# A change to a kernel

A Trainium2 kernel in raw Bass. Each change is traced through the code before it is run; then its result is given, and at the end why.

## The inputs

From the reference program:

~~~python
kernel_name = 'mk_conv_attn_hybrid_d4_conv_nchw512_r4_b388df'
~~~

The reference program's inputs, by name, type and shape:

~~~text
x: float32 [16, 128, 16, 16]
L0_conv_wq_r: float32 [128]
L0_conv_wv_r: float32 [64, 128]
L0_conv_w_up: float32 [128, 64]
L0_conv_wq_l: float32 [64, 128]
L0_conv_wv_l: float32 [64, 128]
L1_conv_W_fc: float32 [384, 128]
L1_conv_b_fc: float32 [384]
L1_conv_W_last: float32 [128, 128]
L1_conv_b_last: float32 [128]
L2_attn_Wq: float32 [128, 128]
L2_attn_Wk: float32 [128, 128]
L2_attn_Wv: float32 [128, 128]
L2_attn_Wo: float32 [128, 128]
L2_ffn_gate_weight: float32 [16, 128]
L2_ffn_w1: float32 [16, 512, 128]
L2_ffn_w2: float32 [16, 128, 512]
L3_attn_Wq: float32 [128, 128]
L3_attn_Wk: float32 [128, 128]
L3_attn_Wv: float32 [128, 128]
L3_attn_Wo: float32 [128, 128]
L3_attn_bo: float32 [128]
L3_ffn_Ws: float32 [128, 8]
L3_ffn_bs: float32 [8]
L3_ffn_W1: float32 [8, 128, 512]
L3_ffn_b1: float32 [8, 512]
L3_ffn_W2: float32 [8, 512, 128]
L3_ffn_b2: float32 [8, 128]
~~~

## The kernel

This version passes the check below. Parts that the changes do not touch are left out, as marked.

~~~python
import concourse.bass as bass
from concourse import mybir
from contextlib import ExitStack, contextmanager
FP32 = mybir.dt.float32
FP32R = mybir.dt.float32r
BF16 = mybir.dt.bfloat16
INT32 = mybir.dt.int32
UINT32 = mybir.dt.uint32
ALU = mybir.AluOpType
ACT = mybir.ActivationFunctionType
AX = mybir.AxisListType
C = 128
IMAGES, N = 16, 256
TOKENS = IMAGES * N
TILES = TOKENS // 128
H, D = 8, 16
# ... lines 17 to 19 left out
F = 512
# ... lines 21 to 24 left out
MASKED = -1e30
# ... lines 26 to 30 left out
def stage(nc, name):
    taken = []
    with ExitStack() as ctx:
        def sb(n, shape, dt=FP32):
            return ctx.enter_context(nc.sbuf_tensor(f"{name}_{n}", shape, dt))
        def sem(n):
            taken.append(ctx.enter_context(nc.semaphore(f"{name}_{n}")))
            return taken[-1]
        yield sb, sem
        with nc.Block() as block:
            @block.gpsimd
            def _(pool):
                for s in taken:
                    pool.sem_clear(s)
# ... lines 45 to 51 left out
def spatial_gate(nc, x, x_in, w, xf, tokens, consts, ps):
    with stage(nc, "gate") as (sb, sem):
# ... lines 54 to 56 left out
        mean, dev, square, spread, rstd, peak, total, pooled, gate, summed, vw, halves = (
            small[:, i, :] for i in range(12))
        group_mean = sb("group_mean", [128, IMAGES])
        prob = sb("prob", [128, 2, 2, N])
        weighted = sb("weighted", [128, 2, 2, N])
        wq_wide = sb("wq_wide", [128, 128])
        v_wide = sb("v_wide", [128, 4, 128])
        turned = sb("turned", [128, 3, 128])
# ... lines 65 to 83 left out
        prob_ready = sem("prob_ready")
# ... lines 85 to 97 left out
        tokens_ready = sem("tokens_ready")
        chained = sem("chained")
        with nc.Block() as block:
# ... lines 101 to 131 left out
                nc.tensor.transpose(ps[0:C2, 4, 0:IMAGES], q_small[:], consts["ident"][0:IMAGES, 0:IMAGES])\
# ... lines 133 to 194 left out
            def _(pool):
# ... lines 196 to 201 left out
                for m in range(IMAGES // 2):
# ... lines 203 to 206 left out
                    nc.gpsimd.tensor_tensor(out[:, m % 2, :], gated[:, m % 2].rearrange("p a n -> p (a n)"),
                                            x[:, 2 * m:2 * m + 2, :].rearrange("p b n -> p (b n)"),
                                            ALU.add).then_inc(out_ready, 1)
            @block.vector
            def _(dve):
# ... lines 212 to 216 left out
                nc.vector.tensor_copy(wq_wide[:], w["wq_r"][:, 0:1].to_broadcast([128, 128])).then_inc(weights_ready, 1)
# ... lines 218 to 221 left out
                last.then_inc(stats_ready, 1)
# ... lines 223 to 227 left out
                last.then_inc(mean_ready, 1)
# ... lines 229 to 238 left out
                nc.vector.tensor_tensor(spread, spread, square, ALU.add).then_inc(spread_ready, 1)
                dve.wait_ge(grouped, 2)
                nc.vector.tensor_scalar(dev, ps[:, 0, 0:IMAGES], 1.0 / N, GN_EPS, ALU.mult,
                                        ALU.add).then_inc(var_ready, 1)
                dve.wait_ge(std_ready, 1)
                link(nc.vector.reciprocal(rstd, square))
                for b in range(IMAGES):
                    nc.vector.tensor_scalar(xn[:, b, :], x[:, b, :], group_mean[:, b:b + 1], rstd[:, b:b + 1],
                                            ALU.subtract, ALU.mult).then_inc(xn_ready, 1)
                for m in range(IMAGES // 2 + 2):
                    if m < IMAGES // 2:
                        dve.wait_ge(logits_ready, m + 1)
                        nc.vector.tensor_reduce(out=peak[:, 2 * m:2 * m + 2],
                                                in_=ps[:, 1 + m % 2, :].rearrange("p (b n) -> p b n", b=2),
                                                axis=AX.X, op=ALU.max, negate=True).then_inc(peak_ready, 1)
                    if m >= 2:
                        dve.wait_ge(weighted_ready, m - 1)
                        nc.vector.tensor_reduce(out=pooled[:, 2 * m - 4:2 * m - 2], in_=weighted[:, (m - 2) % 2],
                                                axis=AX.X, op=ALU.add).then_inc(pooled_part, 1)
                dve.wait_ge(prob_ready, IMAGES // 2)
                dve.wait_ge(pooled_part, IMAGES // 2)
                link(nc.vector.reciprocal(peak, total))
                nc.vector.tensor_tensor(pooled, pooled, peak, ALU.mult).then_inc(pooled_ready, 1)
# ... lines 262 to 265 left out
                nc.vector.tensor_tensor(summed, summed, gate, ALU.mult).then_inc(small_on_dve, 1)
                dve.wait_ge(small_on_pe, 3)
                nc.vector.tensor_reduce(out=q_one[:, 0:1], in_=ps[0:IMAGES, 3, 0:C2], axis=AX.X, op=ALU.max,
                                        negate=True).then_inc(small_on_dve, 1)
                dve.wait_ge(small_on_act, 2)
                link(nc.vector.reciprocal(q_one[:, 2:3], q_one[:, 1:2]))
                nc.vector.tensor_scalar(q_small[:], q_exp[:], q_one[:, 2:3], None, ALU.mult).then_inc(small_on_dve, 1)
# ... lines 273 to 283 left out
                for m in range(IMAGES // 2):
# ... lines 285 to 287 left out
                    for a in range(2):
                        b = 2 * m + a
                        last = nc.vector.scalar_tensor_tensor(out=gated[:, m % 2, a, :], in0=xn[:, b, :],
                                                              scalar=gate[:, b:b + 1], in1=place[:, m % 2, a, :],
                                                              op0=ALU.mult, op1=ALU.mult)
                    last.then_inc(gated_ready, 1)
# ... lines 294 to 299 stand in the diff
              "linear": None}[mode]
    blocks = {"softmax": [(0, 0, 256, 0), (1, 0, 256, 256)], "window": [(0, 0, 192, 0), (1, 128, 128, 192)],
              "linear": [(0, 0, 256, 0), (1, 128, 128, 256)]}[mode]
    WIDE = sum(m for _, _, m, _ in blocks)
    ROOM = 384 if mode == "window" else WIDE
    LAG = 6
    with stage(nc, mode) as (sb, sem):
        xs = sb("xs", [128, 2, N])
        full = None if softmax else sb("full", [128, 2, N])
        high = sb("high", [128, 2, 2, N], FP32R)
        low = sb("low", [128, 2, 2, N], FP32R)
        stack = sb("stack", [128, 2, 8, N], FP32R)
        vaug = sb("vaug", [128, 2, 2, H, 32])
        prob = sb("prob", [128, H, ROOM])
        heads = sb("heads", [128, 2, 2, 128])
        recip = sb("recip", [128, 2, 2, 4])
        normed = sb("normed", [128, 2, 2, 4, 16])
        normedT = sb("normedT", [128, 2, 128])
        if softmax:
            negmax = sb("negmax", [128, 2, 2, 4])
            parts = sb("parts", [128, 2, 2, 2, 64], FP32R)
            maxT = sb("maxT", [128, 2, N], FP32R)
        xs_ready = [sem(f"xs_ready{u}") for u in range(2)]
        qk_projected = sem("qk_projected")
# ... lines 324 to 326 left out
        spread = sem("spread")
        query_stacks = sem("query_stacks")
        key_stacks = sem("key_stacks")
        v_projected = sem("v_projected")
        vaug_ready = sem("vaug_ready")
        zeros_set = sem("zeros_set")
        bias_added = sem("bias_added")
        scored = sem("scored")
        max_ready = sem("max_ready")
        high_max = sem("high_max")
        parts_ready = sem("parts_ready")
        max_turned = sem("max_turned")
        maxT_ready = sem("maxT_ready")
        key_scored = sem("key_scored")
        prob_ready = sem("prob_ready")
        causal_kept = sem("causal_kept")
        masked = sem("masked")
        weighted = sem("weighted")
        heads_ready = sem("heads_ready")
        heads_turned = sem("heads_turned")
        recip_ready = sem("recip_ready")
        normed_ready = sem("normed_ready")
        normed_turned = sem("normed_turned")
        normedT_ready = sem("normedT_ready")
        out_projected = sem("out_projected")
        tokens_ready = sem("tokens_ready")
        SCORE, KEY_SCORE, HEADS, MISC = 2, 4, 6, 7
        VALUES, OUTPUT = (MISC, MISC) if softmax else (2, 3)
# ... lines 355 to 385 left out
        def runs(n):
            return not isinstance(n, int) or 0 <= n < IMAGES
# ... lines 388 to 437 left out
                def project(n, u):
                    if after(n, 1):
                        pe.wait_ge(query_stacks, 2 * n)
                    for i in range(2):
                        mm = nc.tensor.matmul(ps[:, u, i * N:(i + 1) * N], w["qk"][:, i, :],
                                              src[:, bass.ds(n * N, N)],
                                              start=True, stop=True)
                    mm.then_inc(qk_projected, 1)
# ... lines 446 to 556 left out
                def turn_normed(n):
                    pe.wait_ge(normed_ready, 2 * n + 2)
                    for a in range(2):
                        mm = nc.tensor.transpose(ps[:, MISC, a * 128:(a + 1) * 128],
                                                 normed[:, a].rearrange("p g h d -> p (g h d)"), ident[:])
                    mm.then_inc(normed_turned, 1)
                def project_out(n):
                    pe.wait_ge(normedT_ready, n + 1)
                    if not softmax and after(n, 1):
                        pe.wait_ge(tokens_ready, n)
                    for a in range(2):
                        mm = nc.tensor.matmul(ps[:, OUTPUT, a * 128:(a + 1) * 128], normedT[:, a, :], w["o"][:],
                                              start=True, stop=True)
                    mm.then_inc(out_projected, 1)
# ... lines 571 to 630 left out
                def take_max(n, g):
                    act.wait_ge(max_turned, 2 * n + g + 1)
                    if after(n, 1):
                        act.wait_ge(key_scored, 8 * n + 4 * g - 4)
                    nc.scalar.activation(maxT[:, g, :], ps[:, SCORE + max_bank[g], 0:N],
                                         ACT.Copy).then_inc(maxT_ready, 1)
                def exponential(n, u, k):
                    act.wait_ge(key_scored, 8 * n + k + 1)
                    if after(n, 1):
                        act.wait_ge(weighted, 2 * n + k // 4 - 1)
                    nc.scalar.activation(prob[:, k, 0:WIDE], ps[:, KEY_SCORE + k % 2, 0:WIDE],
                                         ACT.Exp).then_inc(prob_ready, 1)
                def take_heads(n):
                    act.wait_ge(weighted, 2 * n + 2)
                    if after(n, 1):
                        act.wait_ge(heads_turned, n)
                    nc.scalar.activation(heads[:].rearrange("p g a n -> p (g a n)"), ps[:, HEADS, :],
                                         ACT.Copy).then_inc(heads_ready, 1)
                def take_normed(n):
                    act.wait_ge(normed_turned, n + 1)
                    if after(n, 1):
                        act.wait_ge(out_projected, n)
                    nc.scalar.activation(normedT[:].rearrange("p a n -> p (a n)"), ps[:, MISC, 0:N],
                                         ACT.Copy).then_inc(normedT_ready, 1)
# ... lines 655 to 775 left out
                def add_out(n):
                    dve.wait_ge(out_projected, n + 1)
                    if o_bias is not None and not after(n, 1):
                        dve.wait_ge(bias_added, TILES // 8)
                    at = tokens[:, bass.ds(2 * n, 2), :]
                    nc.vector.tensor_tensor(at, at, ps[:, OUTPUT, 0:N].rearrange("p (a c) -> p a c", a=2),
                                            ALU.add).then_inc(tokens_ready, 1)
# ... lines 783 to 810 left out
def layer_norm(nc, name, tokens, normed, xf, ident, ps, gate=None):
    CHUNK = 8 if gate is None else 4
# ... lines 813 to 817 left out
        turned_sb = sb("turned", [128, 2, CHUNK * 128]) if gate is not None else None
# ... lines 819 to 853 left out
                def normalise(c):
                    dve.wait_ge(scale_ready, c + 1)
                    for t in range(c * CHUNK, (c + 1) * CHUNK, 2):
                        last = nc.vector.tensor_scalar(normed[:, t, :], tokens[:, t, :], mean[:, t:t + 1],
                                                       rstd[:, t:t + 1], ALU.subtract, ALU.mult)
                    last.then_inc(dve_normed, 1)
# ... lines 860 to 939 left out
        first = sb("first", [128, TILES])
# ... lines 941 to 946 left out
        width = slots.shape[1]
# ... lines 948 to 962 left out
            def _(pe):
                pe.wait_ge(chosen_ready, 1)
                flat = select[:].rearrange("p t e -> p (t e)")
                nc.tensor.matmul(ps[:, 0, 0:TILES * experts], consts["before"][:], flat, start=True,
                                 stop=True).then_inc(counted, 1)
                nc.tensor.matmul(ps[:, 1, 0:TILES * experts], consts["ones"][:], flat, start=True,
                                 stop=True).then_inc(counted, 1)
                if beside:
                    beside_tensor(pe)
            @block.scalar
            def _(act):
                act.wait_ge(gap_ready, 1)
                if taken == 2:
                    nc.scalar.activation(first[:], first[:], ACT.Exp).then_inc(exp_ready, 1)
                else:
                    nc.scalar.activation(scratch[:].rearrange("p t e -> p (t e)"),
                                         scratch[:].rearrange("p t e -> p (t e)"), ACT.Exp).then_inc(exp_ready, 1)
                if beside:
                    beside_scalar(act)
            @block.sync
            def _(sp):
                sp.wait_ge(zero_set, 2 if width > C else 1)
                for i in range(tiles // 4):
                    sp.dma_start(slots[512 * i:512 * i + 512, :].rearrange("(a p) c -> p a c", p=128), zero[:])\
                        .then_inc(cleared, 16)
                sp.wait_ge(cleared, tiles // 4 * 16)
# ... lines 989 to 1104 left out
        at = s * 128 if isinstance(s, int) else sp.snap(s * 128)
# ... lines 1106 to 1135 left out
        mm = nc.tensor.matmul(ps[:, bank + r % 2, c * 128:(c + 1) * 128], own[:, r % ring, c * 128:(c + 1) * 128],
                              xT[:, r % 4, :], start=True, stop=True)
    mm.then_inc(up_done, 1)
def expert_sums(nc, slots, tile_expert, w1T, partial, consts, ps):
    with stage(nc, "sums") as (sb, sem):
# ... lines 1141 to 1145 left out
        turned, xT_ready, own_ready, up_done, hidden_ready, summed = (
            sem(n) for n in ("turned", "xT_ready", "own_ready", "up_done", "hidden_ready", "summed"))
        TURN, UP = 0, 2
# ... lines 1149 to 1152 left out
            def _(sp):
                load_slots(sp, slots, xs, loaded, turned, S2)
# ... lines 1155 to 1197 left out
def mix_means(nc, partial, tile_choice, w2, inverse, weight, tokens, consts, ps):
    PARTS = TILES * E2 // 128
    PER = 128 // E2
# ... lines 1201 to 1204 left out
        spread = sb("spread", [128, PER, C])
# ... lines 1206 to 1210 left out
        turned, weightT_ready, means_ready, means_turned, spread_ready, mixed, added, chained = (
            sem(n) for n in ("turned", "weightT_ready", "means_ready", "means_turned", "spread_ready", "mixed",
                             "added", "chained"))
# ... lines 1214 to 1222 left out
                    mm = nc.tensor.transpose(ps[0:S2, 1, c * 128:(c + 1) * 128], partial[:, :, c], consts["ident"][:])
# ... lines 1224 to 1247 left out
            def _(act):
                act.wait_ge(turned, 1)
                nc.scalar.activation(weightT[:].rearrange("p g t -> p (g t)"), ps[:, 0, :],
                                     ACT.Copy).then_inc(weightT_ready, 1)
                act.wait_ge(partial_turned, 1)
                nc.scalar.activation(partial_high[:], ps[0:S2, 1, :], ACT.Copy).then_inc(high_ready, 1)
# ... lines 1254 to 1282 left out
def expert_outputs(nc, slots, outputs, tile_expert, experts, b1_rows, consts, ps):
    with stage(nc, "expert") as (sb, sem):
# ... lines 1285 to 1289 left out
        before = sb("before", [128, 2, F])
# ... lines 1291 to 1296 left out
        turned, xT_ready, own_ready, up_done, before_ready, hidden_ready, down_done, y_ready = (
            sem(n) for n in ("turned", "xT_ready", "own_ready", "up_done", "before_ready", "hidden_ready",
                             "down_done", "y_ready"))
        TURN, UP, DOWN, BIAS = 0, 2, 4, 6
        def inside(s):
            return not isinstance(s, int) or s < S3
        with nc.Block() as block:
            @block.sync
            def _(sp):
                load_slots(sp, slots, xs, loaded, before_ready, S3)
# ... lines 1307 to 1330 left out
                nc.tensor.transpose(ps[:, BIAS, 0:E3 * FC], b1_rows[:], consts["ident"][0:E3 * FC, 0:E3 * FC])\
# ... lines 1332 to 1358 left out
            def _(dve):
# ... lines 1360 to 1372 left out
                def step(s, r):
# ... lines 1374 to 1383 left out
                    nc.vector.tensor_tensor(before[:, r % 2, :].rearrange("p (c n) -> p c n", c=FC),
                                            ps[:, UP + r % 2, :].rearrange("p (c n) -> p c n", c=FC),
                                            own[:, r, at_b1:at_b2, None]
                                            .to_broadcast([128, FC, 128]), ALU.add).then_inc(before_ready, 1)
# ... lines 1388 to 1392 left out
def add_outputs(nc, outputs, weight, tokens, gathered, out_dram, consts, ps):
    with stage(nc, "last") as (sb, sem):
        result = sb("result", [128, 8, 512])
        arrived = [sem(f"arrived{g}") for g in range(8)]
        scaled, added, turned, taken, stored = (sem(n) for n in ("scaled", "added", "turned", "taken", "stored"))
        with nc.Block() as block:
            @block.vector
            def _(dve):
                for g in range(8):
                    at = slice(4 * g, 4 * g + 4)
                    dve.wait_ge(arrived[g], 16)
                    nc.vector.tensor_tensor(gathered[:, at, :], gathered[:, at, :],
                                            weight[:, at, None].to_broadcast([128, 4, C]), ALU.mult).then_inc(scaled, 1)
                    dve.wait_ge(scaled, g + 1)
                    nc.vector.tensor_tensor(tokens[:, at, :], tokens[:, at, :], gathered[:, at, :],
                                            ALU.add).then_inc(added, 1)
            @block.tensor
            def _(pe):
                for g in range(8):
                    pe.wait_ge(added, g + 1)
                    if g >= 2:
                        pe.wait_ge(taken, g - 1)
                    for a in range(4):
                        mm = nc.tensor.transpose(ps[:, g % 2, a * 128:(a + 1) * 128], tokens[:, 4 * g + a, :],
                                                 consts["ident"][:])
                    mm.then_inc(turned, 1)
            @block.scalar
            def _(act):
                for g in range(8):
                    act.wait_ge(turned, g + 1)
                    nc.scalar.activation(result[:, g, :], ps[:, g % 2, :], ACT.Copy).then_inc(taken, 1)
# ... lines 1424 to 1436 left out
def build(nc, a, out):
    with ExitStack() as ctx:
        def sb(name, shape, dt=FP32, into=ctx):
            return into.enter_context(nc.sbuf_tensor(name, shape, dt))
        def sem(name):
            return ctx.enter_context(nc.semaphore(name))
        ps = ctx.enter_context(nc.psum_tensor("ps", [128, 8, 512], FP32))
        tokens = sb("tokens", [128, TILES, C])
        xf = sb("xf", [128, TOKENS])
        rows = sb("rows", [128, TILES, C + 1])
        normed = rows[:, :, 0:C]
        const_all = sb("const_all", [128, sum(width for width in CONSTS.values())])
        consts, at = {}, 0
        for k, width in CONSTS.items():
            consts[k] = const_all[:, at:at + width]
# ... lines 1452 to 1458 stand in the diff
        w = {k: sb(f"w_{k}", shape) for k, (_, shape) in first.items()}
        wqk = [sb(f"wqk{i}", [C, 2, 128]) for i in range(3)]
        wv = [sb(f"wv{i}", [C, 128]) for i in range(3)]
        wo = [sb(f"wo{i}", [128, C]) for i in range(3)]
        q_bias = sb("q_bias", [128, 2])
        v_bias = sb("v_bias", [128, 128])
        o_bias = sb("o_bias", [128, 2, C])
# ... lines 1466 to 1468 left out
        position = sb("position", [128, K2, TILES], UINT32)
# ... lines 1470 to 1475 left out
        slots = nc.dram_tensor("slots", (S2 * 128, C), FP32, kind="Internal").ap()
# ... lines 1477 to 1482 left out
        experts2 = ctx.enter_context(ExitStack())
        w1_raw = sb("w1_raw", [128, E2 * FC, C], into=experts2)
        w2 = sb("w2", [128, E2, F], into=experts2)
        first_input = ctx.enter_context(ExitStack())
# ... lines 1487 to 1497 stand in the diff
            fc_bias = sb("fc_bias", [1, 3 * 128], into=prep)
            fcT = sb("fcT", [C, 3 * 128], into=prep)
            wide_bias = sb("wide_bias", [1, 2 * 128], into=prep)
            turned, copied, biased = sem("turned"), sem("copied"), sem("biased")
            with nc.Block() as block:
                @block.sync
                def _(sp):
                    sp.dma_start(const_all[:], a["const_all"]).then_inc(consts_in, 16)
                    sp.dma_start(const_prep[:], a["const_prep"]).then_inc(raw_in, 16)
                    for k, (source, _) in first.items():
# ... lines 1508 to 1530 left out
                    sp.wait_ge(consts_in, 16 * (1 + len(first)))
                    sp.wait_ge(raw_in, 16 * 17)
                @block.tensor
                def _(pe):
                    pe.wait_ge(consts_in, 16 * (1 + len(first)))
                    pe.wait_ge(raw_in, 16 * 17)
                    for t in range(3):
                        nc.tensor.transpose(ps[:, 0, t * 128:(t + 1) * 128], raw_fc[:, t, :], consts["ident"][:])
                    for i in range(4):
                        nc.tensor.transpose(ps[:, 1, i * 128:(i + 1) * 128], raw[:, i, :], consts["ident"][:])
                    nc.tensor.transpose(ps[:, 2, 0:128], raw[:, 4, :], consts["ident"][:])
                    nc.tensor.transpose(ps[:, 3, 0:E2], raw_gate[:], consts["ident"][0:E2, 0:E2]).then_inc(turned, 1)
# ... lines 1543 to 1549 left out
                    mm.then_inc(turned, 1)
                @block.vector
                def _(dve):
                    dve.wait_ge(turned, 1)
# ... lines 1554 to 1560 stand in the diff
                    nc.vector.tensor_copy(wo[1][:], ps[:, 2, 0:128])
                    nc.vector.tensor_copy(gate2[:], ps[:, 3, 0:E2])
                    dve.wait_ge(copied, 1)
                    fc = fcT[:].rearrange("p (h t d) -> p t h d", h=H, t=3)
                    bias = fc_bias[:].rearrange("p (h t d) -> p t h d", h=H, t=3)
                    scale = float(D) ** -0.5
                    nc.vector.tensor_scalar(wqk[0][:, 0, :].rearrange("p (h d) -> p h d", h=H), fc[:, 0], scale,
                                            None, ALU.mult)
                    nc.vector.tensor_copy(wqk[0][:, 1, :].rearrange("p (h d) -> p h d", h=H), fc[:, 1])
                    nc.vector.tensor_copy(wv[0][:].rearrange("p (h d) -> p h d", h=H), fc[:, 2])
                    nc.vector.tensor_scalar(wqk[1][:, 0, :], ps[:, 1, 128:256], scale, None, ALU.mult)
                    nc.vector.tensor_copy(wqk[1][:, 1, :], ps[:, 1, 256:384])
                    nc.vector.tensor_scalar(wide_bias[:, 0:128].rearrange("p (h d) -> p h d", h=H), bias[:, 0], scale,
                                            None, ALU.mult)
                    nc.vector.tensor_copy(wide_bias[:, 128:256].rearrange("p (h d) -> p h d", h=H), bias[:, 1])\
# ... lines 1576 to 1591 stand in the diff
            route(nc, "route2", E2, K2, S2, None, consts, normed, slots, position, tile_expert, weight2, inverse,
                  tile_choice, ps, beside=turn_experts(nc, w1_raw, w1T, experts_in, ident, ps))
            expert_sums(nc, slots, tile_expert, w1T, partial, consts, ps)
            mix_means(nc, partial, tile_choice, w2, inverse, weight2, tokens, consts, ps)
# ... lines 1596 to 1598 left out
        with nc.Block() as block:
            @block.sync
            def _(sp):
                sp.dma_start(experts3[:, :, 0:F], a["L3_ffn_W1"].rearrange("e d f -> d e f")).then_inc(last_in, 16)
                for k in range(FC):
                    at = F + k * C
# ... lines 1605 to 1619 left out
            def _(sp):
                sp.wait_ge(last_in, 16 * (FC + 3))
        expert_outputs(nc, slots3, outputs, tile_expert, experts3, b1_rows, consts, ps)
        add_outputs(nc, outputs, weight3, tokens, normed, out, consts, ps)
def constants():
# ... lines 1625 to 1627 left out
    by_query = [row + 128 * i - column for i in range(2)]
    by_key = [column - (row + 128 * i) for i in range(2)]
    def blocks(first, second):
# ... lines 1631 to 1633 left out
    p3, column3 = np.arange(128)[:, None, None], np.arange(128)[None, None]
    pair = np.arange(4)[None, :, None]
    same = (p3 // 16 == 2 * pair + column3 // 64) & (p3 % 16 == column3 % 16)
    time = column3 % 64 // 16
    spread = np.stack([same & (time % 2 == 0), same & (time % 2 == 1),
                       same & (time // 2 == 0), same & (time // 2 == 1)], 1)
    arrays = {
        "ident": np.eye(128, dtype=np.float32),
        "group": (p // GROUP == p.T // GROUP).astype(np.float32) / GROUP,
        "before": (p < p.T).astype(np.float32),
        "ones": np.ones((128, 128), np.float32),
# ... lines 1645 to 1658 stand in the diff
    import concourse.bacc as bacc
    from concourse.bass_utils import run_bass_kernel_spmd
    nc = bacc.Bacc("TRN2", target_bir_lowering=False, num_devices=1)
    given = {k: np.ascontiguousarray(v) for k, v in inputs.items()}
    given.update({f"const_{k}": v for k, v in constants().items()})
    arrays, tensors = {}, {}
    for name, value in given.items():
        arrays[f"in_{name}"] = value
        tensors[name] = nc.dram_tensor(f"in_{name}", value.shape, mybir.dt.from_np(value.dtype),
# ... lines 1668 to 1672 left out
~~~

## The check

Each version is built for the chip and then run in the instruction-level simulator with its race detector on. The run must end, and the outputs must be finite and agree with the reference within bounds. A version can fail by a data race, a semaphore race, a deadlock, NaN or inf, wrong values, a read of memory that it has not written, or a refusal by the build. The simulator fills memory that was never written with NaN and refuses most reads of bytes that still belong to an earlier tile.

## Change 1, to the kernel above

~~~diff
--- before.py
+++ after.py
@@ -294,6 +294,373 @@
                     for b in (2 * m + 4, 2 * m + 5):
                         if b < IMAGES:
                             widen(b)
+def attend(nc, mode, src, tokens, w, consts, q_bias, key_scale, v_bias, o_bias, pick, window_mask, ps):
+    ident = consts["ident"]
+    windowed = mode == "window"
+    pieces = [(0, 0, 128, 0), (1, 64, 192, 128)] if windowed else [(0, 0, 256, 0), (1, 0, 256, 256)]
+    blocks = [(0, 0, 192, 0), (1, 128, 128, 192)] if windowed else [(0, 0, 256, 0), (1, 0, 256, 256)]
+    WIDE = sum(m for _, _, m, _ in blocks)
+    ROOM = 384 if windowed else WIDE
+    LAG = 5
+    SLOTS = 4 * IMAGES
+    SCORE, KEY_SCORE, PROJECT, HEADS, TURN, MISC = 0, 2, 4, 5, 6, 7
+    with stage(nc, mode) as (sb, sem):
+        query = sb("query", [128, 3, N])
+        key = sb("key", [128, 3, 2, N])
+        negmax = sb("negmax", [128, 2, 2, 4, 2])
+        parts = sb("parts", [128, 2, 128], FP32R)
+        maxT = sb("maxT", [128, 2, N], FP32R)
+        vaug = sb("vaug", [128, 2, 2, 2, 4, 32])
+        prob = sb("prob", [128, 4, 2, ROOM])
+        heads = sb("heads", [128, 2, 2, 128])
+        recip = sb("recip", [128, 16])
+        normed = sb("normed", [128, 2, 128])
+        normedT = sb("normedT", [128, 2, 128])
+        zeros_set = sem("zeros_set")
+        bias_added = sem("bias_added")
+        qk_projected = sem("qk_projected")
+        query_ready = sem("query_ready")
+        even_ready = sem("even_ready")
+        odd_ready = sem("odd_ready")
+        v_projected = sem("v_projected")
+        vaug_ready = sem("vaug_ready")
+        scored = sem("scored")
+        max_ready = sem("max_ready")
+        high_max = sem("high_max")
+        parts_ready = sem("parts_ready")
+        max_turned = sem("max_turned")
+        maxT_ready = sem("maxT_ready")
+        key_scored = sem("key_scored")
+        prob_ready = sem("prob_ready")
+        causal_kept = sem("causal_kept")
+        masked = sem("masked")
+        weighted = sem("weighted")
+        heads_ready = sem("heads_ready")
+        heads_turned = sem("heads_turned")
+        recip_ready = sem("recip_ready")
+        normed_ready = sem("normed_ready")
+        normed_turned = sem("normed_turned")
+        normedT_ready = sem("normedT_ready")
+        out_projected = sem("out_projected")
+        tokens_ready = sem("tokens_ready")
+        def runs(n):
+            return 0 <= n < IMAGES
+        def tiles(m):
+            return (2 * (m % 2), 2 * (m % 2) + 1), m // 2
+        with nc.Block() as block:
+            @block.gpsimd
+            def _(pool):
+                nc.gpsimd.memset(parts[:].bitcast(FP32), 0.0).then_inc(zeros_set, 1)
+                nc.gpsimd.memset(vaug[:], 0.0).then_inc(zeros_set, 1)
+                pool.wait_ge(zeros_set, 2)
+                nc.gpsimd.memset(vaug[:, :, :, :, :, 16:17], 1.0).then_inc(zeros_set, 1)
+                if windowed:
+                    nc.gpsimd.memset(prob[:, :, :, WIDE:], 0.0).then_inc(zeros_set, 1)
+                    pool.wait_ge(zeros_set, 4)
+                if o_bias is not None:
+                    for t in range(0, TILES, 8):
+                        nc.gpsimd.tensor_tensor(tokens[:, t:t + 8, :], tokens[:, t:t + 8, :],
+                                                o_bias[:, None, :].to_broadcast([128, 8, C]), ALU.add)\
+                            .then_inc(bias_added, 1)
+                if windowed:
+                    for t in range(SLOTS):
+                        pool.wait_ge(prob_ready, t + 1)
+                        both = prob[:, t % 4].rearrange("p h (b n) -> p h b n", b=2)
+                        causal, recent = both[:, :, :, 0:128], both[:, :, :, 64:192]
+                        nc.gpsimd.affine_select(out=causal, in_=causal, pattern=[[0, 2], [0, 2], [1, 128]], base=0,
+                                                channel_multiplier=-1, compare_op=ALU.is_ge, fill=0.0)\
+                            .then_inc(causal_kept, 1)
+                        pool.wait_ge(causal_kept, t + 1)
+                        nc.gpsimd.affine_select(out=recent, in_=recent, pattern=[[0, 2], [0, 2], [-1, 128]], base=-1,
+                                                channel_multiplier=1, compare_op=ALU.is_ge, fill=0.0)\
+                            .then_inc(masked, 1)
+            @block.tensor
+            def _(pe):
+                def project(n):
+                    if n >= 1:
+                        pe.wait_ge(query_ready, n)
+                        pe.wait_ge(even_ready, n)
+                        pe.wait_ge(odd_ready, n)
+                    if n >= 5:
+                        pe.wait_ge(tokens_ready, n - 4)
+                    for i in range(2):
+                        mm = nc.tensor.matmul(ps[:, PROJECT, i * N:(i + 1) * N], w["qk"][:, i, :],
+                                              src[:, n * N:(n + 1) * N], start=True, stop=True)
+                    mm.then_inc(qk_projected, 1)
+                def project_v(n):
+                    if n >= 1:
+                        pe.wait_ge(maxT_ready, n)
+                    for a in range(2):
+                        mm = nc.tensor.matmul(ps[:, MISC, a * 128:(a + 1) * 128],
+                                              src[:, n * N + a * 128:n * N + (a + 1) * 128], w["v"][:],
+                                              start=True, stop=True)
+                    mm.then_inc(v_projected, 1)
+                def score_pairs(s):
+                    t = s - LAG
+                    first, second = [], []
+                    if s < SLOTS:
+                        n, m = s // 4, s % 4
+                        if m == 0:
+                            pe.wait_ge(query_ready, n + 1)
+                            pe.wait_ge(even_ready, n + 1)
+                        if m == 2:
+                            pe.wait_ge(odd_ready, n + 1)
+                        if s >= 1:
+                            pe.wait_ge(max_ready, s)
+                    if t >= 0:
+                        if t % 4 == 0:
+                            pe.wait_ge(maxT_ready, t // 4 + 1)
+                        if t >= 1:
+                            pe.wait_ge(prob_ready, t)
+                    def by_query(i, piece):
+                        n, m = s // 4, s % 4
+                        groups, odd = tiles(m)
+                        rows = slice(32 * groups[i], 32 * groups[i] + 32)
+                        a, from_, width, at = piece
+                        return nc.tensor.matmul(ps[:, SCORE + i, at:at + width], query[rows, n % 3, a * 128:(a + 1) * 128],
+                                                key[rows, n % 3, odd, from_:from_ + width], start=True, stop=True)
+                    def less_maximum(i, block):
+                        n, m = t // 4, t % 4
+                        groups, odd = tiles(m)
+                        rows = slice(32 * groups[i], 32 * groups[i] + 32)
+                        b, from_, width, at = block
+                        nc.tensor.matmul(ps[:, KEY_SCORE + i, at:at + width], pick[rows, odd, :],
+                                         maxT[rows, n % 2, from_:from_ + width], start=True, stop=False)
+                    def by_key(i, block):
+                        n, m = t // 4, t % 4
+                        groups, odd = tiles(m)
+                        rows = slice(32 * groups[i], 32 * groups[i] + 32)
+                        b, from_, width, at = block
+                        return nc.tensor.matmul(ps[:, KEY_SCORE + i, at:at + width],
+                                                key[rows, n % 3, odd, b * 128:(b + 1) * 128],
+                                                query[rows, n % 3, from_:from_ + width], start=False, stop=True)
+                    for r in range(2):
+                        if t >= 0:
+                            for i in range(2):
+                                less_maximum(i, blocks[r])
+                        for i in range(2):
+                            if s < SLOTS:
+                                mm = by_query(i, pieces[r])
+                                if r == 1:
+                                    mm.then_inc(scored, 1)
+                            if t >= 0:
+                                mm = by_key(i, blocks[r])
+                                if r == 1:
+                                    mm.then_inc(key_scored, 1)
+                def turn_max(n):
+                    pe.wait_ge(parts_ready, n + 1)
+                    pe.wait_ge(vaug_ready, n + 1)
+                    for a in range(2):
+                        mm = nc.tensor.transpose(ps[:, MISC, a * 128:(a + 1) * 128], parts[:, a].bitcast(FP32), ident)
+                    mm.then_inc(max_turned, 1)
+                def weigh(n, g):
+                    if g == 0:
+                        pe.wait_ge(vaug_ready, n + 1)
+                        if n >= 1:
+                            pe.wait_ge(heads_ready, n)
+                    pe.wait_ge(masked if windowed else prob_ready, 4 * n + 2 * g + 2)
+                    products = [(0, 0, 192, 0), (1, 128, 128, 192)] if windowed else [(0, 0, 256, 0), (1, 0, 256, 256)]
+                    for b, from_, width, at in products:
+                        for r in range(4):
+                            c = g * N + from_
+                            mm = nc.tensor.matmul(ps[32 * r:32 * r + 32, HEADS, c:c + width], vaug[:, n % 2, b, g, r, :],
+                                                  prob[:, 2 * g + r // 2, r % 2, at:at + width], start=b == 0,
+                                                  stop=b == 1, skip_group_check=windowed)
+                    mm.then_inc(weighted, 1)
+                def turn_heads(n):
+                    pe.wait_ge(heads_ready, n + 1)
+                    if n >= 1:
+                        pe.wait_ge(normedT_ready, n)
+                    for g in range(2):
+                        for a in range(2):
+                            mm = nc.tensor.transpose(ps[:, TURN, (2 * g + a) * 128:(2 * g + a + 1) * 128],
+                                                     heads[:, g, a, :], ident)
+                    mm.then_inc(heads_turned, 1)
+                def turn_normed(n):
+                    pe.wait_ge(normed_ready, 2 * n + 2)
+                    for a in range(2):
+                        mm = nc.tensor.transpose(ps[:, TURN, a * 128:(a + 1) * 128], normed[:, a], ident)
+                    mm.then_inc(normed_turned, 1)
+                def project_out(n):
+                    pe.wait_ge(normedT_ready, n + 1)
+                    pe.wait_ge(odd_ready, min(n + 5, IMAGES))
+                    for a in range(2):
+                        mm = nc.tensor.matmul(ps[:, PROJECT, a * 128:(a + 1) * 128], normedT[:, a, :],
+                                              w["o"][:], start=True, stop=True)
+                    mm.then_inc(out_projected, 1)
+                project(0)
+                for s in range(4 * (IMAGES + 3)):
+                    n, j = s // 4, s % 4
+                    if s < SLOTS + LAG:
+                        score_pairs(s)
+                    if j == 0:
+                        if runs(n - 1):
+                            turn_max(n - 1)
+                        if runs(n + 1):
+                            project(n + 1)
+                        if runs(n - 3):
+                            turn_normed(n - 3)
+                    if j == 1 and runs(n - 2):
+                        weigh(n - 2, 1)
+                    if j == 2:
+                        if runs(n):
+                            project_v(n)
+                        if runs(n - 3):
+                            project_out(n - 3)
+                        if runs(n - 2):
+                            turn_heads(n - 2)
+                    if j == 3 and runs(n - 1):
+                        weigh(n - 1, 0)
+            @block.scalar
+            def _(act):
+                def take_query(n):
+                    act.wait_ge(qk_projected, n + 1)
+                    if n >= 3:
+                        act.wait_ge(key_scored, 8 * n - 16)
+                    if q_bias is not None:
+                        took = nc.scalar.activation(query[:, n % 3, :], ps[:, PROJECT, 0:N], ACT.Identity,
+                                                    bias=q_bias[:, 0:1])
+                    else:
+                        took = nc.scalar.activation(query[:, n % 3, :], ps[:, PROJECT, 0:N], ACT.Copy)
+                    took.then_inc(query_ready, 1)
+                def take_even(n):
+                    nc.scalar.activation(key[:, n % 3, 0, :], ps[:, PROJECT, N:2 * N], ACT.Identity,
+                                         scale=key_scale[:, 0:1], bias=key_scale[:, 2:3]).then_inc(even_ready, 1)
+                def take_max(n):
+                    act.wait_ge(max_turned, n + 1)
+                    if n >= 2:
+                        act.wait_ge(key_scored, 8 * (n - 1))
+                    nc.scalar.activation(maxT[:, n % 2, :], ps[:, MISC, 0:N], ACT.Copy).then_inc(maxT_ready, 1)
+                def exponential(t):
+                    act.wait_ge(key_scored, 2 * t + 2)
+                    if t >= 4:
+                        act.wait_ge(weighted, 2 * (t // 4 - 1) + t % 4 // 2 + 1)
+                    nc.scalar.activation(prob[:, t % 4, :, 0:WIDE], ps[:, KEY_SCORE:KEY_SCORE + 2, 0:WIDE],
+                                         ACT.Exp).then_inc(prob_ready, 1)
+                def take_heads(n):
+                    act.wait_ge(weighted, 2 * n + 2)
+                    if n >= 1:
+                        act.wait_ge(heads_turned, n)
+                    nc.scalar.activation(heads[:].rearrange("p g a n -> p (g a n)"), ps[:, HEADS, :],
+                                         ACT.Copy).then_inc(heads_ready, 1)
+                def take_normed(n):
+                    act.wait_ge(normed_turned, n + 1)
+                    if n >= 1:
+                        act.wait_ge(out_projected, n)
+                    nc.scalar.activation(normedT[:].rearrange("p a n -> p (a n)"), ps[:, TURN, 0:N],
+                                         ACT.Copy).then_inc(normedT_ready, 1)
+                take_query(0)
+                take_even(0)
+                for s in range(4 * (IMAGES + 3)):
+                    n, j = s // 4, s % 4
+                    if 0 <= s - LAG < SLOTS:
+                        exponential(s - LAG)
+                    if j == 0:
+                        if runs(n - 1):
+                            take_max(n - 1)
+                        if runs(n + 1):
+                            take_query(n + 1)
+                    if j == 1:
+                        if runs(n + 1):
+                            take_even(n + 1)
+                        if runs(n - 3):
+                            take_normed(n - 3)
+                    if j == 2 and runs(n - 2):
+                        take_heads(n - 2)
+            @block.vector
+            def _(dve):
+                def take_odd(n):
+                    dve.wait_ge(even_ready, n + 1)
+                    nc.vector.tensor_scalar(key[:, n % 3, 1, :], ps[:, PROJECT, N:2 * N], key_scale[:, 1:2],
+                                            key_scale[:, 3:4], ALU.mult, ALU.add).then_inc(odd_ready, 1)
+                def take_values(n):
+                    dve.wait_ge(v_projected, n + 1)
+                    if n == 0:
+                        dve.wait_ge(zeros_set, 3)
+                    if n >= 2:
+                        dve.wait_ge(weighted, 2 * n - 2)
+                    for a in range(2):
+                        out = vaug[:, n % 2, a, :, :, 0:16]
+                        got = ps[:, MISC, a * 128:(a + 1) * 128].rearrange("p (r g d) -> p g r d", g=2, d=D)
+                        if v_bias is None:
+                            last = nc.vector.tensor_copy(out, got)
+                        else:
+                            last = nc.vector.tensor_tensor(
+                                out, got, v_bias[:].rearrange("p (r g d) -> p g r d", g=2, d=D), ALU.add)
+                    last.then_inc(vaug_ready, 1)
+                def maximum(s):
+                    (r, _), odd = tiles(s % 4)
+                    dve.wait_ge(scored, 2 * s + 2)
+                    if not windowed:
+                        last = nc.vector.tensor_reduce(out=negmax[:, s // 4 % 2, :, r:r + 2, odd].rearrange("p a r -> p r a"),
+                                                       in_=ps[:, SCORE:SCORE + 2, :].rearrange(
+                                                           "p r (a n) -> p r a n", a=2),
+                                                       axis=AX.X, op=ALU.max, negate=True)
+                    else:
+                        for i in range(2):
+                            for a, _, width, at in pieces:
+                                got = ps[:, SCORE + i, at:at + width]
+                                last = nc.vector.tensor_tensor_reduce(
+                                    out=got, in0=got, in1=window_mask[:, at:at + width], scale=1.0, scalar=MASKED,
+                                    op0=ALU.add, op1=ALU.max, accum_out=negmax[:, s // 4 % 2, a, r + i, odd:odd + 1])
+                    last.then_inc(max_ready, 1)
+                def split_max(n):
+                    dve.wait_ge(max_ready, 4 * n + 4)
+                    if n == 0:
+                        dve.wait_ge(zeros_set, 1)
+                    else:
+                        dve.wait_ge(max_turned, n)
+                    split = parts[:].rearrange("p a (r h i) -> p a r h i", r=4, i=2)
+                    high, low = split[:, :, :, 0:2, 0], split[:, :, :, 0:2, 1]
+                    if not windowed:
+                        nc.vector.tensor_copy(high, negmax[:, n % 2]).then_inc(high_max, 1)
+                        dve.wait_ge(high_max, n + 1)
+                        nc.vector.tensor_tensor(low, negmax[:, n % 2], high.bitcast(FP32), ALU.subtract)\
+                            .then_inc(parts_ready, 1)
+                    else:
+                        nc.vector.tensor_scalar(high, negmax[:, n % 2], -1.0, None, ALU.mult).then_inc(high_max, 1)
+                        dve.wait_ge(high_max, n + 1)
+                        for a in range(2):
+                            last = nc.vector.scalar_tensor_tensor(
+                                out=low[:, a], in0=negmax[:, n % 2, a], scalar=-1.0, in1=high[:, a].bitcast(FP32),
+                                op0=ALU.mult, op1=ALU.subtract)
+                        last.then_inc(parts_ready, 1)
+                def normalise(n):
+                    dve.wait_ge(heads_turned, n + 1)
+                    turned = ps[:, TURN, :].rearrange("p (g a r d) -> p g a r d", g=2, a=2, r=4)
+                    nc.vector.reciprocal(recip[:], turned[:, :, :, :, 16].rearrange("p g a r -> p (g a r)"))\
+                        .then_inc(recip_ready, 1)
+                    dve.wait_ge(recip_ready, n + 1)
+                    if n >= 1:
+                        dve.wait_ge(normed_turned, n)
+                    for a in range(2):
+                        nc.vector.tensor_tensor(
+                            normed[:, a].rearrange("p (r g d) -> p g r d", g=2, d=D), turned[:, :, a, :, 0:16],
+                            recip[:].rearrange("p (g a r) -> p g a r", g=2, a=2)[:, :, a, :, None]
+                            .to_broadcast([128, 2, 4, 16]), ALU.mult).then_inc(normed_ready, 1)
+                def add_out(n):
+                    dve.wait_ge(out_projected, n + 1)
+                    if o_bias is not None and n == 0:
+                        dve.wait_ge(bias_added, TILES // 8)
+                    at = tokens[:, 2 * n:2 * n + 2, :]
+                    nc.vector.tensor_tensor(at, at, ps[:, PROJECT, 0:N].rearrange("p (a c) -> p a c", a=2),
+                                            ALU.add).then_inc(tokens_ready, 1)
+                take_odd(0)
+                for s in range(4 * (IMAGES + 3)):
+                    n, j = s // 4, s % 4
+                    if s < SLOTS:
+                        maximum(s)
+                        if j == 3:
+                            split_max(n)
+                    if j == 1 and runs(n + 1):
+                        take_odd(n + 1)
+                    if j == 2 and runs(n):
+                        take_values(n)
+                    if j == 3:
+                        if runs(n - 2):
+                            normalise(n - 2)
+                        if runs(n - 3):
+                            add_out(n - 3)
 def attention(nc, mode, src, tokens, w, ident, q_bias, v_bias, o_bias, spread_rows, pick, mask, ps):
     softmax = mode != "linear"
     pieces = {"softmax": [(0, 0, 256, 0), (1, 0, 256, 256)], "window": [(0, 0, 128, 0), (1, 64, 192, 128)],
@@ -1452,7 +1819,8 @@
             at += width
         window = sb("window", [128, 320], BF16)
         spread_rows = sb("spread_rows", [128, 4, 4, 128], FP32R)
-        pick = sb("pick", [128, 4, 128], FP32R)
+        pick = sb("pick", [128, 2, 128], FP32R)
+        key_scale = sb("key_scale", [128, 2, 4])
         first = {"wq_r": (a["L0_conv_wq_r"].rearrange("(c o) -> c o", o=1), [C, 1]),
                  "wv_r": (a["L0_conv_wv_r"], [C2, C]), "w_up": (a["L0_conv_w_up"], [C, C2]),
                  "wq_l": (a["L0_conv_wq_l"], [C2, C]), "wv_l": (a["L0_conv_wv_l"], [C2, C])}
@@ -1487,11 +1855,12 @@
         x = sb("x", [128, IMAGES, N], into=first_input)
         x_in = [sem(f"x_in{i}") for i in range(4)]
         with ExitStack() as prep:
-            prep_widths = (320, 4 * 4 * 128, 4)
+            prep_widths = (320, 4 * 4 * 128, 2, 4)
             const_prep = sb("const_prep", [128, sum(prep_widths)], into=prep)
             window32 = const_prep[:, 0:prep_widths[0]]
             spread32 = const_prep[:, prep_widths[0]:sum(prep_widths[0:2])]
-            pick32 = const_prep[:, sum(prep_widths[0:2]):]
+            pick32 = const_prep[:, sum(prep_widths[0:2]):sum(prep_widths[0:3])]
+            parity32 = const_prep[:, sum(prep_widths[0:3]):]
             raw_fc = sb("raw_fc", [128, 3, C], into=prep)
             raw = sb("raw", [128, 5, C], into=prep)
             raw_gate = sb("raw_gate", [E2, C], into=prep)
@@ -1554,7 +1923,8 @@
                     nc.vector.tensor_copy(window[:], window32)
                     nc.vector.tensor_copy(spread_rows[:].rearrange("p i g n -> p (i g n)"), spread32)
                     nc.vector.tensor_copy(rows[:, :, C:C + 1].bitcast(UINT32), consts["token"][:, :, None])
-                    nc.vector.tensor_copy(pick[:], pick32[:, :, None].to_broadcast([128, 4, 128]))
+                    nc.vector.tensor_copy(pick[:], pick32[:, :, None].to_broadcast([128, 2, 128]))
+                    nc.vector.tensor_copy(key_scale[:], parity32[:, None, :].to_broadcast([128, 2, 4]))
                     nc.vector.tensor_copy(fcT[:], ps[:, 0, 0:384]).then_inc(copied, 1)
                     nc.vector.tensor_copy(wo[0][:], ps[:, 1, 0:128])
                     nc.vector.tensor_copy(wv[1][:], ps[:, 1, 384:512])
@@ -1576,16 +1946,18 @@
                         .then_inc(biased, 1)
                     dve.wait_ge(turned, 2)
                     nc.vector.tensor_copy(q_bias[:], ps[:, 4, 0:2])
+                    nc.vector.tensor_tensor(key_scale[:, 0, 2:4], parity32[:, 0:2],
+                                            ps[:, 4, 1:2].to_broadcast([128, 2]), ALU.mult)
                     nc.vector.tensor_copy(v_bias[:], ps[:, 5, 0:128])
         ident = consts["ident"]
         masks = {"rows": window, "keep": consts["causal"]}
         weights = [{"qk": wqk[i], "v": wv[i], "o": wo[i]} for i in range(3)]
         spatial_gate(nc, x, x_in, w, xf, tokens, consts, ps)
         first_input.close()
-        attention(nc, "softmax", xf, tokens, weights[0], ident, q_bias, v_bias, o_bias[:, 0, :], spread_rows, pick,
-                  masks, ps)
+        attend(nc, "softmax", xf, tokens, weights[0], consts, q_bias, key_scale[:, 0], v_bias, o_bias[:, 0, :], pick,
+               None, ps)
         layer_norm(nc, "norm0", tokens, normed, xf, ident, ps)
-        attention(nc, "window", xf, tokens, weights[1], ident, None, None, None, spread_rows, pick, masks, ps)
+        attend(nc, "window", xf, tokens, weights[1], consts, None, key_scale[:, 1], None, None, pick, window, ps)
         layer_norm(nc, "norm1", tokens, normed, None, ident, ps, gate2)
         with ExitStack() as turning:
             w1T = sb("w1T", [128, E2, F], into=turning)
@@ -1645,14 +2017,15 @@
         "window": blocks(seen(by_query[0])[:, 0:128], seen(by_query[1])[:, 64:]).astype(np.float32),
         "causal": blocks(by_key[0] >= 0, by_key[1][:, 128:] >= 0).astype(np.float32),
         "spread": spread.reshape(128, 16 * 128).astype(np.float32),
-        "pick": ((p % 64 < 8) & (p % 4 == np.arange(4)[None])).astype(np.float32),
+        "pick": ((p % 32 < 4) & (p % 32 // 2 == np.arange(2)[None])).astype(np.float32),
+        "parity": ((p // 16 % 2 == np.arange(4)[None]) & (np.arange(4)[None] < 2)).astype(np.float32),
         "index": np.tile(np.arange(E2, dtype=np.float32) - E2, (128, 1)),
         "row": p.astype(np.float32),
         "token": (p + 128 * np.arange(TILES)[None]).astype(np.float32),
         "tile": np.tile(np.arange(S2, dtype=np.float32), (128, 1)),
         "part": (p // E2 == np.arange(128 // E2)[None]).astype(np.float32),
     }
-    prep = [arrays.pop(k) for k in ("window", "spread", "pick")]
+    prep = [arrays.pop(k) for k in ("window", "spread", "pick", "parity")]
     return {"all": np.concatenate([arrays[k] for k in CONSTS], 1), "prep": np.concatenate(prep, 1)}
 def kernel(**inputs):
     import numpy as np
~~~

### Trace

1. Hunks in order.
- Hunk 1 adds `attend`: PSUM banks SCORE 0-1, KEY_SCORE 2-3, PROJECT 4, HEADS 5, TURN 6, MISC 7; new SBUF tiles and about 27 semaphores, LAG 5, SLOTS 64.
- Hunk 2 narrows `pick` to [128, 2, 128] and adds `key_scale` [128, 2, 4].
- Hunk 3 widens `prep_widths` by `parity32`.
- Hunk 4 fills `pick` and `key_scale`.
- Hunk 5 writes the bias part of `key_scale` and swaps the softmax and window calls to `attend`.
- Hunk 6 changes the `pick` constant, adds `parity`, and appends it to `prep`.

2. Constants. Prep order is window, spread, pick (2), parity (4), which matches `(320, 4 * 4 * 128, 2, 4)`. Parity columns 2 and 3 are zero by `np.arange(4) < 2`, so `key_scale[:, 1, 2:4]` is 0 and the window bias is finite. `key_scale[:, 0, 2:4]` is rewritten after `dve.wait_ge(turned, 2)`, in order on the vector queue after the copy. Every byte has a writer. Whether the linear call still reads a four-wide `pick` rests on left-out lines.

3. Head layout. `tiles(m)` gives m=0: groups 0,1 even; m=1: 2,3 even; m=2: 0,1 odd; m=3: 2,3 odd. `weigh` reads `prob[:, 2 * g + r // 2, r % 2]`, so g=1, r=2 reads slot 3, index 0, which is group 2 odd. `parts` puts a high/low pair at 32r + 2·odd, and `pick` sums rows with `p % 32 // 2 == odd`. The values agree.

4. Does accumulation lose bits? In KEY_SCORE+i, block 0 finishes (start, then by_key) before the block-1 `less_maximum` starts, so its bit clearing hurts nothing. In windowed `weigh`, b=0 clears the bank and quadrant and writes columns 0..191; b=1 at 128..255 adds up to 191 and overwrites beyond, as the Trainium skill's PSUM page states for clear bits. This holds. Row groups i=0 and i=1 write separate banks.

5. Rings. `take_query(3)` waits `key_scored` 8, which covers image 0's four pairs; even follows on ACT and odd waits even. `exponential(4)` waits `weighted` 1, and `exponential(6)` waits 2. `take_values(2)` waits `weighted` 2. `take_max(2)` waits `key_scored` 8. `vaug` is zeroed and its ones set before `zeros_set` 3. Each of these reuses is covered.

6. MISC and TURN. `turn_max(n)` waits `vaug_ready` n+1, and `project_v(n)` waits `maxT_ready` n. `turn_normed(n)` waits both halves of normalise through `normed_ready` 2n+2; `turn_heads(n)` waits `normedT_ready` n. No two engines meet in banks 6 or 7.

7. Deadlock? First trips: s=4 issues `turn_max(0)` after `split_max(0)` at s=3; s=5 asks `maxT_ready` 1, which ACT gives at s=4. Middle, n=8: `project(9)` wants `tokens_ready` 5, that is add_out(4) at s=31, whose project_out(4) was issued at s=30. `project_out(5)` at s=34 wants `odd_ready` 10, given by DVE at s=33. The waits move forward; no cycle appears.

8. PROJECT, bank 4, is shared by `project`, `project_out`, ACT's two reads and two DVE reads. ACT and DVE are separated by `dve.wait_ge(even_ready, n + 1)`. Does anything hold `project_out(n)` off until add_out(n-1) has read? Its lines are:
`pe.wait_ge(normedT_ready, n + 1)`
`pe.wait_ge(odd_ready, min(n + 5, IMAGES))`
Neither names `tokens_ready`. In the middle, project(n+4) earlier on PE waited `tokens_ready` n, which is add_out(n-1). For n=5: project(9) waited 5. Covered.

9. The end. The last project is project(15), at s=56, waiting `tokens_ready` 11. So project_out(11) is covered; project_out(12) at s=62 and later get no such wait, since `runs(16)` is false, and the `min` clamps `odd_ready` at 16, already met.
- project_out(12) against add_out(11): DVE issues add_out(11) at s=59. PE at s=61 waits `max_ready` 61, set by maximum(60), later on DVE's strict FIFO queue. Taking that FIFO's completions in order, as the printed `last.then_inc` lines do, this pair is ordered.
- project_out(13) at s=66 against add_out(12): DVE at s=63 issues maximum(63), split_max(15), normalise(13), add_out(12), in that order. After s=63 there is no `maximum`, and `score_pairs` no longer waits `max_ready`.

10. Can another wait cover that second pair? PE from s=63 to s=66 waits `max_ready` 63, `heads_ready` 14, `prob_ready`, `parts_ready` 16 (split_max(15), before add_out(12)), `vaug_ready` 16 (s=62), `normed_ready` 28 (normalise(13), before add_out(12)), `maxT_ready` 16, `masked` or `prob_ready`, then, beside the `odd_ready` 16 already met, `normedT_ready` 14. That last chain runs through take_normed(13), which waits `normed_turned` 14 and `out_projected` 13, then turn_normed(13), then normalise(13). All of it ends one vector instruction short of add_out(12). DVE's next instruction is normalise(14) at s=67, which waits `heads_turned` 15, issued on PE only after project_out(13). `tokens_ready` 13 is awaited by nobody before the write.

11. So `ps[:, PROJECT, 0:256]` is written by project_out(13) while add_out(12)'s read of the same columns is unordered with it. The same gap recurs at project_out(14) against add_out(13) (s=70, after normalise(14) at s=67), and at project_out(15). The time margin is several instructions wide, so the values would probably still come out right, but nothing orders the pair. It occurs in the softmax call first, and would recur in the window call.

12. Remaining legality: ACT's read of `KEY_SCORE:KEY_SCORE + 2` spans two banks in one pattern, which the skill's errata page allows. Pool touches only SBUF: `prob`, `tokens`, `parts`, `vaug`, `o_bias`. Windowed tail columns 320..383 are zeroed before the masks by `pool.wait_ge(zeros_set, 4)`. DVE instructions here have at most one PSUM tensor input.

13. Weighing: values, rings and liveness hold on the printed lines. The one fault is the missing order on bank 4 in the drain tail, present on every schedule as an absent edge, and the race detector should report it between PE's project_out(13) write and DVE's add_out(12) read. The forecast is a data race.

Verdict before the run: it fails with a data race (chance of passing: 12 in 100).

### Result

The version failed with a data race.

~~~text
PsumBankConflict: PSUM bank conflict (core 0): PE WRITE(ps) and the earlier DVE READ(ps) both use PSUM bank 4, partitions 0-31, and nothing orders them: the earlier instruction is DVE instruction #327 and engine PE is only synchronized with DVE instructions through #326.
Prior Instruction I-3145 : DVE TensorTensor wait:S[softmax_out_projected]>=13 out=[dt.float32@tokens_set+3072:[[4096, 128], [1, 256]]] in=[dt.float32@tokens_set+3072:[[4096, 128], [1, 256]], dt.float32@ps_set+2048:[[4096, 128], [1, 256]]] op=AluOpType.add  update:S[softmax_tokens_ready]++1
Current Instruction I-2274 :  PE Matmult wait:S[softmax_odd_ready]>=16 out=[dt.float32@ps_set+2048:[[4096, 128], [1, 128]]] in=[dt.float32@wo0_set:[[128, 128], [1, 128]], dt.float32@softmax_normedT_set:[[256, 128], [1, 128]]] start_tensor_calc=True stop_tensor_calc=True tile_size=(128, 128) tile_position=(0, 0) 
~~~

## Trying a fix

Steps 9 to 11 found it: the DVE read waits `softmax_out_projected` 13, so it is `add_out(12)`; PE's bank 4 write is `project_out(13)`, ordered only through DVE #326, not #327. `project_out` itself must wait for `tokens_ready` n, in both calls.

~~~diff
--- before.py
+++ after.py
@@ -485,4 +485,6 @@
                     pe.wait_ge(normedT_ready, n + 1)
                     pe.wait_ge(odd_ready, min(n + 5, IMAGES))
+                    if n >= 1:
+                        pe.wait_ge(tokens_ready, n)
                     for a in range(2):
                         mm = nc.tensor.matmul(ps[:, PROJECT, a * 128:(a + 1) * 128], normedT[:, a, :],
~~~

Count n of `tokens_ready` is `add_out(n - 1)`, placed at s = 4n + 11, while `project_out(n)` stands at s = 4n + 14. DVE needs only earlier PE work to get there, so no cycle arises, and all three tail pairs close. The remaining risk is a second fault in the window call, which the first run never reached, or a left-out reader of the narrowed `pick`; both look less likely than a pass. Chance of passing: 86 in 100.

The patched version passed the check.

The pass confirms that the missing order on bank 4 was the fault and that the window call, with the narrowed `pick`, meets the check; the patched version was not run on a chip. The patch cures the fault. For n from 1 to 12 the new wait repeats an order that was already there, so it gives up no part of the change.

## Why change 1 failed

The rule that decides the case is on the Trainium skill's PSUM page: two engines on one bank and quadrant need an order. That page says an overlap raises `PSUM_COLLISION` and spoils reads, so the missing order is a real hazard on a chip; whether this timing overlaps is not run. In the old `attention`, `project_out` waited for `tokens_ready` only where `not softmax`; what guarded its softmax output in `MISC` lies partly in left-out lines.

The trace in hindsight. Steps 9 and 10 hold and decided the case: they compared the last wait inside `project` with the output products that follow it, and then searched PE's other waits for one that reaches the reader.

Step 9 took vector completions in queue order; the result agrees, since the pair reported involves `add_out(12)`, not `add_out(11)`. Step 2 left the linear call's use of `pick` to left-out lines; the patched version settles that for the check. Step 11's later pairs, `project_out(14)` and `project_out(15)`, and the window call are not named by the message; the patched version's wait closes them too.

To carry over. When the order between a write and an earlier read on another engine rests on a wait that belongs to other work, run by hand the last images, where that other work has stopped. Look there for any wait that still reaches the reader. It may name the reader, or it may name a later instruction that is itself ordered after the reader, as the wait on `maximum(61)` does for `project_out(12)`.
